# A change to a kernel

A Trainium2 kernel in raw Bass. Each change is traced through the code before it is run; then its result is given, and at the end why.

## The reference

~~~python
import numpy as np
import jax
import jax.numpy as jnp
def _softmax(x, axis=-1):
    return jax.nn.softmax(x, axis=axis)
def _gelu(x):
    return jax.nn.gelu(x, approximate=True)
def _silu(x):
    return jax.nn.silu(x)
def _sigmoid(x):
    return jax.nn.sigmoid(x)
def _layernorm(x, axis=-1, eps=1e-05):
    m = jnp.mean(x, axis=axis, keepdims=True)
    v = jnp.var(x, axis=axis, keepdims=True)
    return (x - m) / jnp.sqrt(v + eps)
def _scatter_add(tgt, idx, src, axis=0):
    return tgt.at[idx].add(src)
def _segment_sum(src, seg, n):
    return jax.ops.segment_sum(src, seg, n)
kernel_name = 'mk_gnn_resnorm_d2_gnn_r8_ef6e15'
def setup_inputs(seed: int=0):
    np.random.seed(seed)
    _w = jnp.asarray
    def _rec_inputs():
        import jax
        import jax.numpy as jnp
        _gk = jax.random.key(seed)
        x = -0.000202 + 1 * jax.random.normal(jax.random.fold_in(_gk, 1), (6250, 128), jnp.float32)
        _s = jax.random.randint(jax.random.fold_in(_gk, 2), (100000,), 0, 6250, jnp.int32)
        _d = jax.random.randint(jax.random.fold_in(_gk, 3), (100000,), 0, 6250, jnp.int32)
        _loop = jnp.arange(6250, dtype=jnp.int32)
        src = jnp.concatenate([_s, _d, _loop])
        dst = jnp.concatenate([_d, _s, _loop])
        _o = jnp.argsort(dst, stable=True)
        src = src[_o]
        dst = dst[_o]
        edge_type_8 = jax.random.randint(jax.random.fold_in(_gk, 13), (206250,), 0, 8, jnp.int32)
        edge_weight = jax.random.uniform(jax.random.fold_in(_gk, 14), (206250,), jnp.float32, 0.0, 0.999998)
        return (x, src, dst, edge_type_8, edge_weight)
    x, src, dst, edge_type_8, edge_weight = _rec_inputs()
    def _L0_gnn_setup():
        import jax, jax.numpy as jnp
        import numpy as np
        N_NODES = 6250
        N_EDGES = 100000
        IN_DIM = 128
        OUT_DIM = 128
        NUM_RELS = 8
        key = jax.random.key(seed)
        k_feat, k_rel, k_w, k_src, k_dst, k_rt = jax.random.split(key, 6)
        feat = jax.random.normal(k_feat, (N_NODES, IN_DIM), dtype=jnp.float32)
        limit = float(np.sqrt(6.0 / (IN_DIM + OUT_DIM)))
        rel_emb = jax.random.uniform(k_rel, (NUM_RELS, IN_DIM, OUT_DIM), dtype=jnp.float32, minval=-limit, maxval=limit)
        edge_weight = jax.random.uniform(k_w, (N_EDGES,), dtype=jnp.float32)
        src = jax.random.randint(k_src, (N_EDGES,), 0, N_NODES, dtype=jnp.int32)
        dst = jax.random.randint(k_dst, (N_EDGES,), 0, N_NODES, dtype=jnp.int32)
        rel_type = jax.random.randint(k_rt, (N_EDGES,), 0, NUM_RELS, dtype=jnp.int32)
        return {'feat': feat, 'rel_emb': rel_emb, 'edge_weight': edge_weight, 'src': src, 'dst': dst, 'rel_type': rel_type}
    _L0_gnn_all = _L0_gnn_setup()
    _L0_gnn_in = {k: v for k, v in _L0_gnn_all.items() if k in ('rel_emb',)}
    del _L0_gnn_all
    def _L1_gnn_setup():
        import jax, jax.numpy as jnp
        import numpy as np
        N_NODES = 6250
        N_EDGES = 100000
        DIM = 128
        BN_EPS = 1e-05
        key = jax.random.key(seed)
        ks = jax.random.split(key, 12)
        d = DIM
        s = 1.0 / np.sqrt(d)
        x = jax.random.normal(ks[0], (N_NODES, d), dtype=jnp.float32)
        edge_index = jax.random.randint(ks[1], (2, N_EDGES), 0, N_NODES, dtype=jnp.int64)
        W_msg = jax.random.uniform(ks[2], (d, d), jnp.float32, -s, s)
        b_msg = jax.random.uniform(ks[3], (d,), jnp.float32, -s, s)
        sa = 1.0 / np.sqrt(2 * d)
        W_att = jax.random.uniform(ks[4], (2 * d, 1), jnp.float32, -sa, sa)
        b_att = jax.random.uniform(ks[5], (1,), jnp.float32, -sa, sa)
        W_ih = jax.random.uniform(ks[6], (3 * d, d), jnp.float32, -s, s)
        b_ih = jax.random.uniform(ks[7], (3 * d,), jnp.float32, -s, s)
        W_hh = jax.random.uniform(ks[8], (3 * d, d), jnp.float32, -s, s)
        b_hh = jax.random.uniform(ks[9], (3 * d,), jnp.float32, -s, s)
        gamma = jnp.ones((d,), jnp.float32)
        beta = jnp.zeros((d,), jnp.float32)
        return {'x': x, 'edge_index': edge_index, 'W_msg': W_msg, 'b_msg': b_msg, 'W_att': W_att, 'b_att': b_att, 'W_ih': W_ih, 'b_ih': b_ih, 'W_hh': W_hh, 'b_hh': b_hh, 'gamma': gamma, 'beta': beta}
    _L1_gnn_all = _L1_gnn_setup()
    _L1_gnn_in = {k: v for k, v in _L1_gnn_all.items() if k in ('W_msg', 'b_msg', 'W_att', 'b_att', 'W_ih', 'b_ih', 'W_hh', 'b_hh', 'gamma', 'beta')}
    del _L1_gnn_all
    return {'x': x, 'src': src, 'dst': dst, 'edge_type_8': edge_type_8, 'edge_weight': edge_weight, 'L0_gnn_rel_emb': _L0_gnn_in['rel_emb'], 'L1_gnn_W_msg': _L1_gnn_in['W_msg'], 'L1_gnn_b_msg': _L1_gnn_in['b_msg'], 'L1_gnn_W_att': _L1_gnn_in['W_att'], 'L1_gnn_b_att': _L1_gnn_in['b_att'], 'L1_gnn_W_ih': _L1_gnn_in['W_ih'], 'L1_gnn_b_ih': _L1_gnn_in['b_ih'], 'L1_gnn_W_hh': _L1_gnn_in['W_hh'], 'L1_gnn_b_hh': _L1_gnn_in['b_hh'], 'L1_gnn_gamma': _L1_gnn_in['gamma'], 'L1_gnn_beta': _L1_gnn_in['beta']}
def reference(x, src, dst, edge_type_8, edge_weight, L0_gnn_rel_emb, L1_gnn_W_msg, L1_gnn_b_msg, L1_gnn_W_att, L1_gnn_b_att, L1_gnn_W_ih, L1_gnn_b_ih, L1_gnn_W_hh, L1_gnn_b_hh, L1_gnn_gamma, L1_gnn_beta):
    import jax
    import jax.numpy as jnp
    def _L0_gnn_ref(feat, rel_emb, edge_weight, src, dst, rel_type):
        import jax, jax.numpy as jnp
        import numpy as np
        N_NODES = 6250
        N_EDGES = 100000
        IN_DIM = 128
        OUT_DIM = 128
        NUM_RELS = 8
        src_feat = feat[src]
        num_rels = rel_emb.shape[0]
        msg = jnp.zeros((src_feat.shape[0], rel_emb.shape[2]), dtype=src_feat.dtype)
        for r in range(num_rels):
            mask = (rel_type == r)[:, None]
            msg = msg + jnp.where(mask, src_feat @ rel_emb[r], jnp.zeros((), dtype=src_feat.dtype))
        msg = msg * edge_weight[:, None]
        return jax.ops.segment_sum(msg, dst, num_segments=feat.shape[0])
    def _L1_gnn_ref(x, edge_index, W_msg, b_msg, W_att, b_att, W_ih, b_ih, W_hh, b_hh, gamma, beta):
        import jax, jax.numpy as jnp
        import numpy as np
        N_NODES = 6250
        N_EDGES = 100000
        DIM = 128
        BN_EPS = 1e-05
        num_nodes, d = x.shape
        src = edge_index[0]
        dst = edge_index[1]
        xs = x[src]
        xd = x[dst]
        att = jax.nn.sigmoid(xs @ W_att[:d] + xd @ W_att[d:] + b_att)
        messages = (xs @ W_msg + b_msg) * att
        aggregated = jax.ops.segment_sum(messages, dst, num_segments=num_nodes)
        gi = aggregated @ W_ih.T + b_ih
        gh = x @ W_hh.T + b_hh
        i_r, i_z, i_n = jnp.split(gi, 3, axis=1)
        h_r, h_z, h_n = jnp.split(gh, 3, axis=1)
        r = jax.nn.sigmoid(i_r + h_r)
        z = jax.nn.sigmoid(i_z + h_z)
        n = jnp.tanh(i_n + r * h_n)
        h_new = (1.0 - z) * n + z * x
        mean = jnp.mean(h_new, axis=0)
        var = jnp.var(h_new, axis=0)
        return gamma * (h_new - mean) * jax.lax.rsqrt(var + BN_EPS) + beta
    edge_index = jnp.stack([src, dst])
    x = _layernorm(x + _L0_gnn_ref(x, L0_gnn_rel_emb, edge_weight, src, dst, edge_type_8), axis=-1)
    x = _layernorm(x + _L1_gnn_ref(x, edge_index, L1_gnn_W_msg, L1_gnn_b_msg, L1_gnn_W_att, L1_gnn_b_att, L1_gnn_W_ih, L1_gnn_b_ih, L1_gnn_W_hh, L1_gnn_b_hh, L1_gnn_gamma, L1_gnn_beta), axis=-1)
    return x
_drawn_inputs = setup_inputs
def setup_inputs(seed=0):
    import zlib
    import numpy as np
    out = dict(_drawn_inputs(seed))
    spreads = {'L1_gnn_gamma': (1.0, 0.2), 'L1_gnn_beta': (0.0, 0.1)}
    factors = {'L1_gnn_b_ih': 4.217, 'L1_gnn_b_hh': 5.288}
    for name, (base, spread) in spreads.items():
        noise = np.random.default_rng([zlib.crc32(name.encode()), seed]).standard_normal(out[name].shape)
        drawn = base * np.exp(spread * noise) if base else spread * noise
        out[name] = jnp.asarray(drawn.astype(out[name].dtype))
    for name, factor in factors.items():
        out[name] = (out[name] * factor).astype(out[name].dtype)
    return out
~~~

## The kernel

This version passes the check below. Parts that the changes do not touch are left out, as marked.

~~~python
import concourse.bass as bass
from concourse import mybir
from contextlib import ExitStack
F32 = mybir.dt.float32
I32 = mybir.dt.int32
F16 = mybir.dt.float16
U32 = mybir.dt.uint32
ALU = mybir.AluOpType
ACT = mybir.ActivationFunctionType
AX = mybir.AxisListType
P = 128
NODES = 6250
FEAT = 128
RELS = 8
EDGES = 206250
EPS = 1e-5
TILES = 13
GROUP = TILES * P
GROUPS = -(-EDGES // GROUP)
LAST_EDGES = EDGES - (GROUPS - 1) * GROUP
SLOTS = 4
ROUNDS = GROUPS // SLOTS
WINDOW = 58
WINDOWS = -(-NODES // WINDOW)
BLOCKS = -(-NODES // P)
LAST_ROWS = NODES - (BLOCKS - 1) * P
PADDED = BLOCKS * P
SUM_COLS = PADDED + WINDOW
CHUNK = 448
CHUNKS = PADDED // CHUNK
MSG_ROW = FEAT + 1
MSG_ALL = FEAT + 2
PANEL = 8
PANELS = -(-GROUPS // PANEL)
LAST_PANEL = GROUPS - (PANELS - 1) * PANEL
CHUNK_BLOCKS = 7
COUNT_CHUNKS = BLOCKS // CHUNK_BLOCKS
BANK_BLOCKS = 8
BANKS = -(-BLOCKS // BANK_BLOCKS)
BANK_COLS = BANK_BLOCKS * WINDOW
PANEL_COLS = PANEL * WINDOW
TILE_WINDOW = 16
KEYS = BLOCKS * TILE_WINDOW
TILE_START = [min(max(round(P * NODES / EDGES * t) - 5, 0), WINDOW - TILE_WINDOW) for t in range(TILES)]
HOT_SLOTS = 4
WORDS = 6
ROWS_WORD = 4
COUNT_COLS = BLOCKS * WINDOW
NO_MATCH = -1.0
REL_TURN = 8
REL_TURNS = (BLOCKS - 1) // REL_TURN
BASE_TURN = 1
WORDS_TURN = 2
WORD_STORES = 4
QUAD = 4
QUAD_COLS = QUAD * P
QUADS = -(-BLOCKS // QUAD)
X1_BATCHES = ((0, 5), (5, 9), (9, QUADS))
AHEAD = X1_BATCHES[0][1]
OUT_BATCHES = ((0, 4), (4, 8), (8, 11), (11, QUADS))
assert TILE_START[-1] + TILE_WINDOW == WINDOW and PANELS % 2 == 0 and COUNT_CHUNKS * CHUNK_BLOCKS == BLOCKS
assert GROUPS % WORD_STORES == 0 and REL_TURNS * REL_TURN + 1 == BLOCKS and ROUNDS * SLOTS == GROUPS and (BLOCKS - 1) % 4 == 0 and CHUNKS * CHUNK == PADDED
def build(nc, x, src, dst, edge_type, edge_weight, rel_emb, w_msg, b_msg, w_att, b_att, w_ih, b_ih,
          w_hh, b_hh, gamma, beta, out):
    ctx = ExitStack()
    with ctx:
        def sb(name, shape, dt=F32):
            return ctx.enter_context(nc.sbuf_tensor(name, shape, dt))
        def sem(name):
            return ctx.enter_context(nc.semaphore(name))
        rel_table = nc.dram_tensor("rel_table", (NODES, RELS * FEAT), F32, kind="Internal").ap()
        rel_table_rows = rel_table.rearrange("n (r f) -> (n r) f", r=RELS)
        count_table = nc.dram_tensor("count_table", (GROUPS, P, COUNT_COLS), F16, kind="Internal").ap()
        edge_table = nc.dram_tensor("edge_table", (P, GROUPS * WORDS * TILES), I32, kind="Internal").ap()
        msg_table = nc.dram_tensor("msg_table", (NODES, MSG_ROW), F32, kind="Internal").ap()
        ident = sb("ident", [P, P])
# ... lines 77 to 95 left out
        nodes_t = node_space[:, 0:PADDED]
        sums_t = node_space[:, PADDED:]
        att_rows = sb("att_rows", [P, SUM_COLS])
        row_space = sb("row_space", [P, BLOCKS * MSG_ALL])
        node_rows = row_space[:, 0:PADDED]
# ... lines 101 to 151 left out
        psum = ctx.enter_context(nc.psum_tensor("psum", [P, 8, 512], F32))
# ... lines 153 to 187 left out
            def __init__(self, tag, slots):
                self.words_here = [sem(f"words_here_{tag}{s}") for s in range(slots)]
                self.rows_here = [sem(f"rows_here_{tag}{s}") for s in range(slots)]
                self.sigmoids_ready = sem(f"sigmoids_ready_{tag}")
                self.shifted = sem(f"shifted_{tag}")
                self.select_ready = sem(f"select_ready_{tag}")
                self.summed = sem(f"summed_{tag}")
                self.added = sem(f"added_{tag}")
# ... lines 196 to 227 left out
        n_input = sem("n_input")
# ... lines 229 to 236 left out
        y_scaled = sem("y_scaled")
        y_turned = sem("y_turned")
        y_copied = sem("y_copied")
        y_stats = sem("y_stats")
        out_dve = sem("out_dve")
# ... lines 242 to 244 left out
        def bank_width(c):
            return min(BANK_BLOCKS, BLOCKS - c * BANK_BLOCKS) * WINDOW
        def over_blocks(engine, body):
            with engine.Fori(0, (BLOCKS - 1) // 4) as r:
                for s in range(4):
                    body(r * 4 + s, r, s)
            body(BLOCKS - 1, (BLOCKS - 1) // 4, 0)
        def quad_blocks(q):
            return range(q * QUAD, min((q + 1) * QUAD, BLOCKS))
        def quad_cols(q):
            return slice(q * QUAD_COLS, min((q + 1) * QUAD_COLS, PADDED))
        def quad_width(q):
            return len(quad_blocks(q)) * P
        def quad_rows(array, q):
            rows = array[q * QUAD_COLS:min((q + 1) * QUAD_COLS, NODES), :]
            blocks = len(quad_blocks(q))
            return rows.rearrange("(b p) f -> p b f", b=blocks), P if blocks > 1 else LAST_ROWS
        def rel_turns(engine, body, first, end):
            with engine.Fori(first, end) as turn:
                for s in range(REL_TURN):
                    body(turn * REL_TURN + s, turn, s)
        def load_edges(engine, to, array, here):
            full = (GROUPS - 1) * GROUP
            engine.dma_start(to[0:GROUPS - 1, :],
                             array[0:full].rearrange("(g e) -> g e", e=GROUP)).then_inc(here, 16)
            engine.dma_start(to[GROUPS - 1:GROUPS, 0:LAST_EDGES],
                             array[full:EDGES].rearrange("(g e) -> g e", g=1)).then_inc(here, 16)
        def msg_block(i):
            return row_space[:, columns(i, MSG_ALL)]
        def columns(i, width):
            return slice(i * width, (i + 1) * width) if isinstance(i, int) else bass.ds(i * width, width)
        def by_case(engine, windows_fit, every):
            case_value = engine.value_load(case_i[0:1, 0:1], min_val=0, max_val=1)
            with engine.If(case_value < 1):
                windows_fit()
            with engine.Else():
                every()
        def over_panels(engine, body):
            with engine.Fori(0, PANELS // 2 - 1) as turn:
                for parity in range(2):
                    body(turn * 2 + parity, turn, parity, PANEL)
            body(PANELS - 2, PANELS // 2 - 1, 0, PANEL)
            body(PANELS - 1, PANELS // 2 - 1, 1, LAST_PANEL)
        WORD_COLS = WORDS * TILES
        def load_words(sp, g, s, here):
            sp.dma_start(words[:, s, :, :].rearrange("p w t -> p (w t)"),
                         edge_table[:, columns(g, WORD_COLS)]).then_inc(here, 16)
        @block.sync
        def _(sp):
            def load_x(turn, half):
                first = turn * REL_TURN + half * 4
                sp.wait_ge(x_turned, first + 4)
                sp.dma_start(x_slots[:, half * 4:half * 4 + 4, :],
                             x[bass.ds(first * P, 4 * P), :].rearrange("(b p) f -> p b f", b=4))\
                  .then_inc(x_here[half], 16)
            def store_rows(i, turn, s):
                sp.wait_ge(rel_copied, i + 3)
                rows = LAST_ROWS if isinstance(i, int) and i == BLOCKS - 1 else P
                sp.dma_start(rel_table[bass.ds(i * P, rows), :], table_slots[0:rows, s % 4, :])\
                  .then_inc(rel_stored[s % 4], 16)
# ... lines 305 to 323 left out
            def words_layer0():
                with sp.Fori(0, ROUNDS) as r:
                    for s in range(SLOTS):
                        g = r * SLOTS + s
                        sp.wait_ge(one_window.added, g + 1)
                        load_words(sp, g, s, one_window.words_here[s])
            def words_all(layer):
                sems = all_windows[layer]
                def run():
                    with sp.Fori(0, GROUPS) as g:
                        sp.wait_ge(sems.added, g * WINDOWS + 1)
                        load_words(sp, g, 0, sems.words_here[0])
                return run
            by_case(sp, words_layer0, words_all(0))
            def counts_layer1():
                for s in range(2):
                    sp.wait_ge(counts_stored[s], 16 * (2 * ROUNDS + 1))
                def load_counts(k, turn, parity, groups):
                    for c in range(COUNT_CHUNKS):
                        sp.wait_ge(factors_ready, k * BLOCKS + (c + 1) * CHUNK_BLOCKS)
                        cols = slice(c * CHUNK_BLOCKS * WINDOW, (c + 1) * CHUNK_BLOCKS * WINDOW)
                        counts_from = count_table[bass.ds(k * PANEL, groups), :, cols]
                        sp.dma_start(counts[:, c, 0:groups, :], counts_from.rearrange("g p n -> p g n"))\
                          .then_inc(counts_here[c], 16)
                over_panels(sp, load_counts)
            def tables_layer1():
                sp.wait_ge(msg_biased, QUADS)
                def store_messages(i, r, s):
                    rows = LAST_ROWS if isinstance(i, int) and i == BLOCKS - 1 else P
                    sp.dma_start(msg_table[bass.ds(i * P, rows), :], msg_block(i)[0:rows, 0:MSG_ROW])\
                      .then_inc(msg_stored[s], 16)
                over_blocks(sp, store_messages)
                words_all(1)()
            by_case(sp, counts_layer1, tables_layer1)
            for q in range(QUADS):
                sp.wait_ge(out_dve, q + 1)
                sp.wait_ge(out_act, min(q + 1, QUADS - 1))
                to, partitions = quad_rows(out, q)
                sp.dma_start(to, node_rows[0:partitions, quad_cols(q)].rearrange("p (b f) -> p b f", f=FEAT))\
                  .then_inc(out_stored, 16)
            sp.wait_ge(out_stored, 16 * QUADS)
        @block.gpsimd
        def _(pool):
            pool.memset(ident[:, :], 0.0).then_inc(ident_made, 1)
            pool.memset(ones[:, :], 1.0).then_inc(consts_made, 1)
            pool.memset(eps[:, :], EPS).then_inc(consts_made, 1)
# ... lines 370 to 388 left out
            pool.dma_start(w_hh_rows[:, :, :], w_hh.rearrange("(g p) f -> p g f", p=P)).then_inc(weights_here, 16)
            pool.dma_start(b_ih_c[:, :], b_ih.rearrange("(g p) -> p g", p=P), allow_slow_non_contiguous=True).then_inc(weights_here, 16)
            pool.dma_start(b_hh_c[:, :], b_hh.rearrange("(g p) -> p g", p=P), allow_slow_non_contiguous=True).then_inc(weights_here, 16)
            pool.dma_start(gamma_c[:, :], gamma.rearrange("(p a) -> p a", a=1)).then_inc(weights_here, 16)
            pool.dma_start(beta_c[:, :], beta.rearrange("(p a) -> p a", a=1)).then_inc(weights_here, 16)
# ... lines 394 to 409 left out
            pool.wait_ge(words_stored, 16 * WORD_STORES)
            pool.memset(sums_t[:, :], 0.0).then_inc(sums_clear, 1)
            def gather_group(table, width, plane, s, rows_here):
                pool.sem_inc(gathers_begun, 1)
                for t in range(TILES):
                    pool.indirect_dma_start(
                        out=gathered[:, s, t, 0:width], out_offset=None, in_=table,
                        in_offset=bass.IndirectOffsetOnAxis(ap=words[:, s, plane, t:t + 1].bitcast(U32),
                                                            axis=0)).then_inc(rows_here, 16)
            def gather_layer0():
                sems = one_window
                with pool.Fori(0, ROUNDS) as r:
                    for s in range(SLOTS):
                        pool.wait_ge(sems.words_here[s], (r + 1) * 16)
                        gather_group(rel_table_rows, FEAT, ROWS_WORD, s, sems.rows_here[s])
            def gather_all(layer, table, width):
                sems = all_windows[layer]
                def run():
                    with pool.Fori(0, GROUPS) as g:
                        pool.wait_ge(sems.words_here[0], (g + 1) * 16)
                        gather_group(table, width, ROWS_WORD + layer, 0, sems.rows_here[0])
                return run
# ... lines 432 to 436 left out
            def clear_sums(q):
                pool.wait_ge(rows_added, q + 3)
                last_col = SUM_COLS if q == QUADS - 1 else quad_cols(q).stop
                pool.memset(sums_t[:, q * QUAD_COLS:last_col], 0.0).then_inc(sums_clear, 1)
            def bias_messages(q):
                blocks = quad_blocks(q)
                pool.wait_ge(msg_copied, blocks[-1] // 2 + 3)
                rows = row_space[:, blocks[0] * MSG_ALL:(blocks[-1] + 1) * MSG_ALL]\
                    .rearrange("p (b m) -> p b m", b=len(blocks))
                pool.tensor_add(rows, rows, table_bias[:, :].rearrange("p (b m) -> p b m", b=1)
                                .broadcast_to((P, len(blocks), MSG_ALL))).then_inc(msg_biased, 1)
# ... lines 448 to 453 left out
            def q_windows():
                def fill(k, turn, parity, groups):
                    pool.wait_ge(sigmoids_ready, (k + 1) * BLOCKS)
                    for i in range(groups):
                        base = pool.value_load(base_row[0:1, bass.ds(k * PANEL + PANEL + i, 1)], min_val=0,
                                               max_val=NODES - 1)
                        last = pool.tensor_copy(q_panel[:, parity, i * WINDOW:(i + 1) * WINDOW],
                                                att_rows[:, bass.ds(base, WINDOW)])
                    last.then_inc(q_ready, 1)
                pool.wait_ge(att_copied, QUADS + 2)
                pool.wait_ge(att_end_clear, 1)
                over_panels(pool, fill)
            def gather_messages():
                for s in range(4):
                    pool.wait_ge(msg_stored[s], 16 * ((BLOCKS - 1) // 4 + (2 if s == 0 else 1)))
                gather_all(1, msg_table, MSG_ROW)()
            by_case(pool, q_windows, gather_messages)
        @block.scalar
        def _(act):
# ... lines 473 to 483 left out
            def copy_xt(i, turn, s):
                act.wait_ge(x_turned, i + 9)
                act.wait_ge(rel_mm, i + 1)
                nc.scalar.activation(xt_slots[:, s % 2, :], psum[:, 2 + s % 2, 0:P], ACT.Copy)\
                  .then_inc(xt_copied, 1)
            def evacuate(i, turn, s):
                act.wait_ge(rel_mm, i + 3)
                act.wait_ge(rel_stored[s % 4], (turn * 2 + s // 4 + 1) * 16)
                nc.scalar.activation(table_slots[:, s % 4, :].rearrange("p (h m) -> p h m", h=2),
                                     psum[:, 4 + 2 * (s % 2):6 + 2 * (s % 2), :], ACT.Copy)\
                  .then_inc(rel_copied, 1)
            def both(i, turn, s):
                copy_xt(i + 1, turn, (s + 1) % REL_TURN)
                evacuate(i, turn, s)
            copy_xt(0, 0, 0)
            rel_turns(act, both, 0, WORDS_TURN)
            for t in range(TILES):
                act.wait_ge(edges_turned, t + 1)
                nc.scalar.activation(
                    edge_words[:, :, ROWS_WORD:WORDS, t].rearrange("p g w -> p w g"),
                    psum[:, 2 + t % 2, 0:256].rearrange("p (w g) -> p w g", w=2)[:, :, 0:GROUPS],
                    ACT.Copy).then_inc(words_act, 1)
            rel_turns(act, both, WORDS_TURN, REL_TURNS)
            evacuate(BLOCKS - 1, REL_TURNS, 0)
# ... lines 508 to 521 left out
            def nothing():
                act.nop()
# ... lines 524 to 533 left out
            def deviations(n, batch):
                blocks = slice(batch[0] * QUAD, min(batch[1] * QUAD, BLOCKS))
                act.wait_ge(norm_step[n], 5)
                nc.scalar.activation(norm[:, 5, blocks], norm[:, 4, blocks], ACT.Sqrt, bias=eps[:, 0:1])\
                  .then_inc(std_ready[n], 1)
            def copy_att(q):
                act.wait_ge(att_mm, q + 1)
                nc.scalar.activation(att_rows[:, quad_cols(q)], psum[:, 6 + q % 2, 0:quad_width(q)], ACT.Copy)\
                  .then_inc(att_copied, 1)
            def copy_messages(q):
                for i in quad_blocks(q)[::2]:
                    act.wait_ge(msg_mm, i // 2 + 1)
                    cols = min(2, BLOCKS - i) * MSG_ALL
                    nc.scalar.activation(row_space[:, i * MSG_ALL:i * MSG_ALL + cols],
                                         psum[:, 4 + i // 2 % 2, 0:cols], ACT.Copy).then_inc(msg_copied, 1)
            for q in range(QUADS):
                for n, batch in enumerate(X1_BATCHES):
# ... lines 551 to 558 left out
            copy_att(QUADS - 1)
            act.wait_ge(att_copied, QUADS + 2)
            act.wait_ge(att_end_clear, 1)
            def sigmoids_layer1():
                act.wait_ge(msg_biased, QUADS)
                def squash(k, turn, parity, groups):
                    act.wait_ge(q_ready, k + 1)
                    for b in range(BLOCKS):
                        act.wait_ge(factors_used, k * BLOCKS + b + 1)
                        nc.scalar.activation(factors[:, b % CHUNK_BLOCKS, 0:groups * WINDOW],
                                             q_panel[:, parity, 0:groups * WINDOW], ACT.Sigmoid,
                                             bias=msg_rows[:, b, FEAT:MSG_ROW]).then_inc(sigmoids_ready, 1)
                over_panels(act, squash)
            def sigmoids_all():
                sems = all_windows[1]
                with act.Fori(0, GROUPS) as g:
                    with act.Fori(0, WINDOWS) as w:
                        act.wait_ge(sems.rows_here[0], (g + 1) * (16 * TILES))
                        act.wait_ge(sems.added, g * WINDOWS + w + 1)
                        for t in range(TILES):
                            last = nc.scalar.activation(
                                select[:, 0, t, :], att_rows[:, bass.ds(w * WINDOW, WINDOW)],
                                ACT.Sigmoid, bias=gathered[:, 0, t, FEAT:MSG_ROW])
                        last.then_inc(sems.sigmoids_ready, 1)
            by_case(act, sigmoids_layer1, sigmoids_all)
            def gates(j, half):
                act.wait_ge(gates_mm, j + 1)
                act.wait_ge(h_ready, j + 1)
                for gate in range(2):
                    nc.scalar.activation(gru[:, half, gate, :], psum[:, 4 * half + gate, 0:CHUNK],
                                         ACT.Sigmoid, bias=gate_bias[:, gate:gate + 1]).then_inc(rz_ready, 1)
                act.wait_ge(n_input, j + 3)
                nc.scalar.activation(gru[:, half, 3, :], gru[:, half, 2, :], ACT.Tanh, bias=b_ih_c[:, 2:3])\
                  .then_inc(n_ready, 1)
            with act.Fori(0, CHUNKS // 2) as r:
                for half in (1, 0):
                    gates(r * 2 + 1 - half, half)
            act.wait_ge(bn_step, 1)
            nc.scalar.activation(bn[:, 2:3], bn[:, 1:2], ACT.Sqrt, bias=eps[:, 0:1]).then_inc(bn_std, 1)
            act.wait_ge(bn_ready, 1)
            def scale_h(q):
                nc.scalar.activation(sums_t[:, quad_cols(q)], sums_t[:, quad_cols(q)], ACT.Identity,
                                     bias=bn[:, 6:7], scale=bn[:, 4:5]).then_inc(y_scaled, 1)
            def out_rows(n):
                first, end = OUT_BATCHES[n]
                deviations(len(X1_BATCHES) + n, OUT_BATCHES[n])
                act.wait_ge(norm_step[len(X1_BATCHES) + n], 7)
                for q in range(first, end):
                    for i in quad_blocks(q)[1::2]:
                        last = nc.scalar.activation(node_rows[:, columns(i, P)], node_rows[:, columns(i, P)],
                                                    ACT.Identity, bias=norm[:, 1, i:i + 1],
                                                    scale=norm[:, 6, i:i + 1])
                    if len(quad_blocks(q)) > 1:
                        last.then_inc(out_act, 1)
            scale_h(0)
            scale_h(1)
            for q in range(QUADS):
                if q + 2 < QUADS:
                    scale_h(q + 2)
                act.wait_ge(y_turned, q + 1)
                nc.scalar.activation(node_rows[:, quad_cols(q)], psum[:, q % 4, 0:quad_width(q)], ACT.Copy)\
                  .then_inc(y_copied, 1)
                for n, (first, end) in enumerate(OUT_BATCHES):
                    if q == min(end + 1, QUADS - 1):
                        out_rows(n)
        @block.tensor
        def _(pe):
            pe.sem_inc(rel_mm, 2)
            pe.sem_inc(x_turned, REL_TURN)
            pe.sem_inc(one_window.summed, 2)
            pe.sem_inc(hot_used, HOT_SLOTS)
            pe.sem_inc(factors_used, CHUNK_BLOCKS)
            def turn_x(i, turn, s):
                pe.wait_ge(x_here[s // 4], (turn + 1) * 16)
                pe.wait_ge(xt_copied, i + 1)
                nc.tensor.transpose(psum[:, 2 + s % 2, 0:P], x_slots[:, s, :], ident[:, :])\
                  .then_inc(x_turned, 1)
            def multiply_x(i, turn, s):
                pe.wait_ge(xt_copied, i + 3)
                pe.wait_ge(rel_copied, i + 1)
                for half in range(2):
                    last = nc.tensor.matmul(psum[:, 4 + 2 * (s % 2) + half, :], xt_slots[:, s % 2, :],
                                            rel_w[:, 4 * half:4 * half + 4, :].rearrange("p r o -> p (r o)"),
                                            start=True, stop=True)
                last.then_inc(rel_mm, 1)
            def both(i, turn, s):
                turn_x(i + 1, turn + (s + 1) // REL_TURN, (s + 1) % REL_TURN)
                multiply_x(i, turn, s)
# ... lines 647 to 652 left out
            for n in range(2):
                last = nc.tensor.matmul(psum[:, 0, n * GROUPS:(n + 1) * GROUPS], ones[0:GROUPS, :],
                                        diag[0:GROUPS, n, :], start=True, stop=True)
            last.then_inc(base_spread, 1)
            rel_turns(pe, both, BASE_TURN, WORDS_TURN)
# ... lines 658 to 683 left out
            def sum_group(s, half, bank, sems):
                for t in range(TILES):
                    last = nc.tensor.matmul(psum[:, bank, 0:WINDOW], gathered[:, s, t, 0:FEAT],
                                            select[:, half, t, :], start=(t == 0), stop=(t == TILES - 1))
                last.then_inc(sems.summed, 1)
# ... lines 689 to 701 left out
            def count_tile(t, slot):
                for c in range(BANKS):
                    blocks = min(BANK_BLOCKS, BLOCKS - c * BANK_BLOCKS)
                    to = psum[:, 1 + c, 0:BANK_COLS].rearrange("p (h w) -> p h w", h=BANK_BLOCKS)
                    keys = slice(c * BANK_BLOCKS * TILE_WINDOW, (c * BANK_BLOCKS + blocks) * TILE_WINDOW)
                    last = nc.tensor.matmul(
                        to[:, 0:blocks, TILE_START[t]:TILE_START[t] + TILE_WINDOW], lo_hot[:, slot, :],
                        key_hot[:, slot, keys].rearrange("p (h w) -> p h w", h=blocks),
                        start=(t == 0), stop=(t == TILES - 1), skip_group_check=True)
                last.then_inc(hot_used, 1)
            def products_layer1():
                pe.wait_ge(msg_biased, QUADS)
                def multiply(k, turn, parity, groups):
                    pe.wait_ge(panel_added, k * PANEL + 1)
                    for b in range(BLOCKS):
                        pe.wait_ge(factors_ready, (k + 1) * BLOCKS + b + 1)
                        nc.tensor.matmul(psum[:, parity, 0:groups * WINDOW], msg_rows[:, b, 0:FEAT],
                                         factors[:, b % CHUNK_BLOCKS, 0:groups * WINDOW],
                                         start=(b == 0), stop=(b == BLOCKS - 1)).then_inc(factors_used, 1)
                over_panels(pe, multiply)
            def sum_all(layer):
                sems = all_windows[layer]
                def run():
                    with pe.Fori(0, GROUPS) as g:
                        with pe.Fori(0, WINDOWS) as w:
                            pe.wait_ge(sems.rows_here[0], (g + 1) * (16 * TILES))
                            pe.wait_ge(sems.select_ready, g * WINDOWS + w + 1)
                            sum_group(0, 0, 0, sems)
                return run
            by_case(pe, products_layer0, sum_all(0))
            def turn_quad(q, bank, blocks_from):
                for n, i in enumerate(quad_blocks(q)):
                    last = nc.tensor.transpose(psum[:, bank, n * P:(n + 1) * P],
                                               blocks_from[:, columns(i, P)], ident[:, :])
                return last
            pe.wait_ge(sweep_done[0], 2)
            def turn_sums(q):
                pe.wait_ge(rows_added, q + 1)
                turn_quad(q, q % 2, sums_t).then_inc(sums_turned, 1)
            def multiply_x1(q):
                pe.wait_ge(x1_copied, q + 3)
                pe.wait_ge(att_copied, q + 1)
                nc.tensor.matmul(psum[:, 6 + q % 2, 0:quad_width(q)], att_dst_rep[:, :],
                                 nodes_t[:, quad_cols(q)], start=True, stop=True).then_inc(att_mm, 1)
                for i in quad_blocks(q):
                    pair = i // 2
                    if i % 2 == 0:
                        pe.wait_ge(msg_copied, pair + 1)
                    last = nc.tensor.matmul(
                        psum[:, 4 + pair % 2, i % 2 * MSG_ALL:(i % 2 + 1) * MSG_ALL],
                        nodes_t[:, columns(i, P)], table_w[:, :], start=True, stop=True)
                    if i % 2 == 1 or i == BLOCKS - 1:
                        last.then_inc(msg_mm, 1)
            pe.wait_ge(rep_ready, 1)
            for q in range(AHEAD):
                turn_sums(q)
            for q in range(QUADS):
                if q + AHEAD < QUADS:
                    turn_sums(q + AHEAD)
                pe.wait_ge(x1_rows_ready, q + 1)
                pe.wait_ge(x1_copied, q + 1)
                turn_quad(q, 2 + q % 2, node_rows).then_inc(x1_turned, 1)
                if q >= 1:
                    multiply_x1(q - 1)
            multiply_x1(QUADS - 1)
            by_case(pe, products_layer1, sum_all(1))
            def gate_products(j, half, first):
                pe.wait_ge(n_input, j + 1)
                cols = bass.ds(j * CHUNK, CHUNK)
                for gate in range(3):
                    nc.tensor.matmul(psum[:, 4 * half + gate, 0:CHUNK], w_hh_t[:, gate, :], nodes_t[:, cols],
                                     start=True, stop=(gate == 2))
                if first:
                    pe.wait_ge(sweep_done[1], 1)
                for gate in range(2):
                    nc.tensor.matmul(psum[:, 4 * half + gate, 0:CHUNK], w_ih_t[:, gate, :], sums_t[:, cols],
                                     start=False, stop=True)
                nc.tensor.matmul(psum[:, 4 * half + 3, 0:CHUNK], w_ih_t[:, 2, :], sums_t[:, cols],
                                 start=True, stop=True).then_inc(gates_mm, 1)
            gate_products(0, 1, True)
            gate_products(1, 0, False)
            with pe.Fori(1, CHUNKS // 2) as r:
                for half in (1, 0):
                    gate_products(r * 2 + 1 - half, half, False)
            for q in range(QUADS):
                pe.wait_ge(y_scaled, q + 1)
                pe.wait_ge(y_copied, q + 1)
                for n, i in enumerate(quad_blocks(q)):
                    to = psum[:, q % 4, n * P:(n + 1) * P]
                    nc.tensor.matmul(to, nodes_t[:, columns(i, P)], ident[:, :], start=True, stop=False)
                    last = nc.tensor.matmul(to, sums_t[:, columns(i, P)], ident[:, :], start=False, stop=True)
                last.then_inc(y_turned, 1)
        @block.vector
        def _(dve):
            v = nc.vector
            dve.sem_inc(rows_added, 2)
            dve.sem_inc(msg_copied, 2)
            dve.sem_inc(att_copied, 2)
            dve.sem_inc(h_ready, 2)
            dve.sem_inc(n_input, 2)
            dve.sem_inc(y_copied, 4)
            dve.sem_inc(one_window.select_ready, 2)
            dve.sem_inc(one_window.added, SLOTS)
            dve.sem_inc(factors_ready, BLOCKS)
            dve.sem_inc(panel_added, 1)
            for layer in range(2):
                dve.sem_inc(all_windows[layer].added, 1)
            tail = slice(LAST_EDGES, GROUP)
            v.memset(x_rows[:, (QUADS - 1) * QUAD_COLS:PADDED], 0.0).then_inc(x_pads_clear, 1)
            v.memset(table_bias[:, MSG_ROW:MSG_ALL], 0.0).then_inc(bias_clear, 1)
            v.memset(raw_dst_big.bitcast(I32)[96:P, tail], 1 << 20).then_inc(pads_set, 1)
            v.memset(raw_dst.bitcast(I32)[96:P, tail], int(NO_MATCH)).then_inc(pads_set, 1)
            v.memset(raw_src[96:P, tail], 0.0).then_inc(pads_set, 1)
            v.memset(raw_type[96:P, tail], 0.0).then_inc(pads_set, 1)
            v.memset(raw_weight[96:P, tail], 0.0).then_inc(pads_set, 1)
            g = slice(0, GROUPS)
            steps = [0]
            def step(*instructions):
                for instruction in instructions:
                    instruction.then_inc(prep_step, 1)
                steps[0] += len(instructions)
                dve.wait_ge(prep_step, steps[0])
            def tiles(raw):
                return raw[g, :].rearrange("g (t e) -> g t e", t=TILES)
            starts = tile_starts[g, :]
            dve.wait_ge(dst_here, 4 * 16)
# ... lines 828 to 838 left out
            dve.wait_ge(ident_made, 2)
            v.tensor_scalar(diag[g, 0, :], ident[g, g], group_lo, None, ALU.mult).then_inc(diag_ready, 1)
            v.tensor_scalar(diag[g, 1, :], ident[g, g], miss[g, TILES:TILES + 1], None, ALU.mult)\
             .then_inc(diag_ready, 1)
# ... lines 843 to 884 left out
            def select_tile(layer, t, s, half, places):
                if layer == 0:
                    return v.tensor_scalar(select[:, half, t, :], window_iota[:, :], places[:, t:t + 1],
                                           words_f[:, s, 1, t:t + 1], ALU.is_equal, ALU.mult)
                return v.scalar_tensor_tensor(select[:, half, t, :], window_iota[:, :], places[:, t:t + 1],
                                              select[:, half, t, :], ALU.is_equal, ALU.mult)
            def add_window(entry, columns_from, added, done):
                base = dve.value_load(base_row[0:1, bass.ds(entry, 1)], min_val=0, max_val=NODES - 1)
                dve.wait_ge(added, done)
                to = sums_t[:, bass.ds(base, WINDOW)]
                v.tensor_add(to, to, columns_from).then_inc(added, 1)
            def layer0():
                sems = one_window
                def select_group(g, r, s):
                    dve.wait_ge(sems.words_here[s], (r + 1) * 16)
                    dve.wait_ge(sems.summed, g + 1)
                    for t in range(TILES):
                        last = select_tile(0, t, s, s % 2, words_f[:, s, 0, :])
                    last.then_inc(sems.select_ready, 1)
                def group(g, r, s, select_next):
                    if select_next:
                        select_group(g + 1, r + (s + 1) // SLOTS, (s + 1) % SLOTS)
                    for t in range(TILES):
                        slot = (s * TILES + t) % HOT_SLOTS
                        dve.wait_ge(hot_used, g * TILES + t + 1)
                        v.tensor_scalar(key_hot[:, slot, :], key_iota, words_f[:, s, 2, t:t + 1],
                                        None, ALU.is_equal)
                        v.tensor_scalar(lo_hot[:, slot, :], key_iota[:, 0:P],
                                        words_f[:, s, 3, t:t + 1], None, ALU.is_equal).then_inc(hot_ready, 1)
                    dve.wait_ge(sems.summed, g + 3)
                    add_window(g + PANEL, psum[:, 0, 0:WINDOW], sems.added, g + SLOTS)
# ... lines 916 to 924 left out
                def scale(k, turn, parity, groups):
                    for b in range(BLOCKS):
                        c = b // CHUNK_BLOCKS
                        factor = factors[:, b % CHUNK_BLOCKS, 0:groups * WINDOW]\
                            .rearrange("p (g w) -> p g w", g=groups)
                        cols = slice(b % CHUNK_BLOCKS * WINDOW, (b % CHUNK_BLOCKS + 1) * WINDOW)
                        if b % CHUNK_BLOCKS == 0:
                            dve.wait_ge(counts_here[c], (k + 1) * 16)
                        dve.wait_ge(sigmoids_ready, (k + 2) * BLOCKS + b + 1)
                        v.tensor_mul(factor, factor, counts[:, c, 0:groups, cols]).then_inc(factors_ready, 1)
                        if b in range(3, 3 + 2 * PANEL, 2):
                            add_before(k, (b - 3) // 2, 1 - parity)
                def add_before(k, i, bank):
                    if i == 0:
                        dve.wait_ge(factors_used, k * BLOCKS + CHUNK_BLOCKS)
                    add_window(k * PANEL + i, psum[:, bank, i * WINDOW:(i + 1) * WINDOW], panel_added,
                               k * PANEL + i + 1)
# ... lines 942 to 944 left out
            def sweep_all(layer):
                sems = all_windows[layer]
                def run():
                    with dve.Fori(0, GROUPS) as g:
                        with dve.Fori(0, WINDOWS) as w:
# ... lines 950 to 962 left out
                            to = sums_t[:, bass.ds(w * WINDOW, WINDOW)]
                            v.tensor_add(to, to, psum[:, 0, 0:WINDOW]).then_inc(sems.added, 1)
                return run
            dve.wait_ge(consts_cast, 3)
# ... lines 967 to 969 left out
            def quad_stats(q, done):
                for i in quad_blocks(q):
                    last = v.bn_stats(stats[:, i, :], node_rows[:, columns(i, P)])
                last.then_inc(done, 1)
            def add_rows(q):
                dve.wait_ge(sums_turned, q + 1)
                v.tensor_add(node_rows[:, quad_cols(q)], x_rows[:, quad_cols(q)],
                             psum[:, q % 2, 0:quad_width(q)]).then_inc(rows_added, 1)
                dve.wait_ge(rows_added, q + 3)
                quad_stats(q, row_stats)
            def normalisers(n, first, end, quads_done):
                sems = norm_step[n]
                b = slice(first * QUAD, min(end * QUAD, BLOCKS))
                dve.wait_ge(quads_done, end)
                v.tensor_add(norm[:, 1, b], stats[:, b, 1], stats[:, b, 4]).then_inc(sems, 1)
                v.tensor_sub(norm[:, 2, b], stats[:, b, 1], stats[:, b, 4]).then_inc(sems, 1)
                v.tensor_add(norm[:, 3, b], stats[:, b, 2], stats[:, b, 5]).then_inc(sems, 1)
                dve.wait_ge(sems, 3)
                v.tensor_scalar(norm[:, 0, b], norm[:, 1, b], 0.5, None, ALU.mult)
                v.tensor_scalar(norm[:, 3, b], norm[:, 3, b], 1.0 / FEAT, None, ALU.mult)
                v.scalar_tensor_tensor(norm[:, 7, b], norm[:, 2, b], 0.25, norm[:, 2, b], ALU.mult, ALU.mult)\
                 .then_inc(sems, 1)
                dve.wait_ge(sems, 4)
                v.tensor_add(norm[:, 4, b], norm[:, 7, b], norm[:, 3, b]).then_inc(sems, 1)
                dve.wait_ge(std_ready[n], 1)
                v.reciprocal(norm[:, 6, b], norm[:, 5, b]).then_inc(sems, 1)
                dve.wait_ge(sems, 6)
                v.scalar_tensor_tensor(norm[:, 1, b], norm[:, 0, b], -1.0, norm[:, 6, b], ALU.mult, ALU.mult)\
                 .then_inc(sems, 1)
            def x1_rows(q):
                for i in quad_blocks(q):
                    last = v.tensor_scalar(node_rows[:, columns(i, P)], node_rows[:, columns(i, P)],
                                           norm[:, 0, i:i + 1], norm[:, 6, i:i + 1],
                                           ALU.subtract, ALU.mult)
                last.then_inc(x1_rows_ready, 1)
# ... lines 1005 to 1015 left out
            v.memset(att_rows[:, PADDED:SUM_COLS], 0.0).then_inc(att_end_clear, 1)
            dve.wait_ge(sums_clear, 1 + QUADS)
            by_case(dve, layer1, sweep_all(1))
            dve.drain().then_inc(sweep_done[1], 1)
            def input_gate(j, half):
                slot = gru[:, half, :, :]
                dve.wait_ge(rz_ready, j * 2 + 2)
                v.scalar_tensor_tensor(slot[:, 4, :], psum[:, 4 * half + 2, 0:CHUNK], b_hh_c[:, 2:3],
                                       slot[:, 0, :], ALU.add, ALU.mult).then_inc(n_step, 1)
                dve.wait_ge(n_step, j + 1)
                v.tensor_add(slot[:, 2, :], slot[:, 4, :], psum[:, 4 * half + 3, 0:CHUNK]).then_inc(n_input, 1)
            def update(j, half, valid):
                cols = bass.ds(j * CHUNK, CHUNK)
                slot = gru[:, half, :, :]
                dve.wait_ge(n_ready, j + 1)
                v.tensor_sub(slot[:, 5, :], nodes_t[:, cols], slot[:, 3, :]).then_inc(h_step, 1)
                dve.wait_ge(h_step, j * 2 + 1)
                v.tensor_mul(slot[:, 5, :], slot[:, 5, :], slot[:, 1, :]).then_inc(h_step, 1)
                dve.wait_ge(h_step, j * 2 + 2)
                v.tensor_add(sums_t[:, cols], slot[:, 5, :], slot[:, 3, :]).then_inc(h_ready, 1)
                dve.wait_ge(h_ready, j + 3)
                v.bn_stats(bn_stats[:, columns(j, 1), :].rearrange("p i s -> p (i s)"),
                           sums_t[:, bass.ds(j * CHUNK, valid)]).then_inc(h_stats, 1)
            input_gate(0, 1)
            with dve.Fori(0, CHUNKS // 2 - 1) as r:
                for half in (1, 0):
                    input_gate(r * 2 + 2 - half, 1 - half)
                    update(r * 2 + 1 - half, half, CHUNK)
            input_gate(CHUNKS - 1, 0)
            update(CHUNKS - 2, 1, CHUNK)
            update(CHUNKS - 1, 0, NODES - (CHUNKS - 1) * CHUNK)
            dve.wait_ge(h_stats, CHUNKS)
            v.bn_aggr(bn[:, 0:2], bn_stats[:, :, :].rearrange("p j s -> p (j s)")).then_inc(bn_step, 1)
            dve.wait_ge(bn_std, 1)
            v.reciprocal(bn[:, 3:4], bn[:, 2:3]).then_inc(bn_step, 1)
            dve.wait_ge(bn_step, 2)
            v.tensor_mul(bn[:, 4:5], bn[:, 3:4], gamma_c[:, :]).then_inc(bn_step, 1)
            dve.wait_ge(bn_step, 3)
            v.tensor_mul(bn[:, 5:6], bn[:, 0:1], bn[:, 4:5]).then_inc(bn_step, 1)
            dve.wait_ge(bn_step, 4)
            v.tensor_sub(bn[:, 6:7], beta_c[:, :], bn[:, 5:6]).then_inc(bn_ready, 1)
            for n, (first, end) in enumerate(OUT_BATCHES):
                for q in range(first, end):
                    dve.wait_ge(y_copied, q + 5)
                    quad_stats(q, y_stats)
                normalisers(len(X1_BATCHES) + n, first, end, y_stats)
                dve.wait_ge(norm_step[len(X1_BATCHES) + n], 7)
                for q in range(first, end):
                    for i in quad_blocks(q)[::2]:
                        last = v.tensor_scalar(node_rows[:, columns(i, P)], node_rows[:, columns(i, P)],
                                               norm[:, 0, i:i + 1], norm[:, 6, i:i + 1],
                                               ALU.subtract, ALU.mult)
                    last.then_inc(out_dve, 1)
INPUTS = ["x", "src", "dst", "edge_type_8", "edge_weight", "L0_gnn_rel_emb", "L1_gnn_W_msg",
          "L1_gnn_b_msg", "L1_gnn_W_att", "L1_gnn_b_att", "L1_gnn_W_ih", "L1_gnn_b_ih",
          "L1_gnn_W_hh", "L1_gnn_b_hh", "L1_gnn_gamma", "L1_gnn_beta"]
def kernel(**inputs):
    import numpy as np
    import concourse.bacc as bacc
    from concourse import mybir as mb
    from concourse.bass_utils import run_bass_kernel_spmd
    nc = bacc.Bacc("TRN2", target_bir_lowering=False, num_devices=1)
    arrays, args = {}, []
    for name in INPUTS:
        a = np.ascontiguousarray(inputs[name])
        arrays[f"in_{name}"] = a
        args.append(nc.dram_tensor(f"in_{name}", a.shape, mb.dt.from_np(a.dtype), kind="ExternalInput").ap())
    out = nc.dram_tensor("out", (NODES, FEAT), F32, kind="ExternalOutput").ap()
    build(nc, *args, out)
    result = run_bass_kernel_spmd(nc, [arrays], core_ids=[0])
    return result.results[0]["out"]
~~~

## The check

Each version is built for the chip and then run in the instruction-level simulator with its race detector on. The run must end, and the outputs must be finite and agree with the reference within bounds. A version can fail by a data race, a semaphore race, a deadlock, NaN or inf, wrong values, a read of memory that it has not written, or a refusal by the build. The simulator fills memory that was never written with NaN and refuses most reads of bytes that still belong to an earlier tile.

## Change 1, to the kernel above

~~~diff
--- before.py
+++ after.py
@@ -269,6 +269,8 @@
                              array[0:full].rearrange("(g e) -> g e", e=GROUP)).then_inc(here, 16)
             engine.dma_start(to[GROUPS - 1:GROUPS, 0:LAST_EDGES],
                              array[full:EDGES].rearrange("(g e) -> g e", g=1)).then_inc(here, 16)
+        def y_bank(q):
+            return (q + 4) % 8
         def msg_block(i):
             return row_space[:, columns(i, MSG_ALL)]
         def columns(i, width):
@@ -616,7 +618,7 @@
                 if q + 2 < QUADS:
                     scale_h(q + 2)
                 act.wait_ge(y_turned, q + 1)
-                nc.scalar.activation(node_rows[:, quad_cols(q)], psum[:, q % 4, 0:quad_width(q)], ACT.Copy)\
+                nc.scalar.activation(node_rows[:, quad_cols(q)], psum[:, y_bank(q), 0:quad_width(q)], ACT.Copy)\
                   .then_inc(y_copied, 1)
                 for n, (first, end) in enumerate(OUT_BATCHES):
                     if q == min(end + 1, QUADS - 1):
@@ -783,14 +785,21 @@
             with pe.Fori(1, CHUNKS // 2) as r:
                 for half in (1, 0):
                     gate_products(r * 2 + 1 - half, half, False)
+            def y_part(q, blocks_from, first):
+                for n, i in enumerate(quad_blocks(q)):
+                    last = nc.tensor.matmul(psum[:, y_bank(q), n * P:(n + 1) * P], blocks_from[:, columns(i, P)],
+                                            ident[:, :], start=first, stop=not first, skip_group_check=True)
+                return last
+            for q in range(8):
+                if q % 4 == 0:
+                    pe.wait_ge(n_input, CHUNKS + 1 + q // 4)
+                y_part(q, nodes_t, True)
             for q in range(QUADS):
                 pe.wait_ge(y_scaled, q + 1)
-                pe.wait_ge(y_copied, q + 1)
-                for n, i in enumerate(quad_blocks(q)):
-                    to = psum[:, q % 4, n * P:(n + 1) * P]
-                    nc.tensor.matmul(to, nodes_t[:, columns(i, P)], ident[:, :], start=True, stop=False)
-                    last = nc.tensor.matmul(to, sums_t[:, columns(i, P)], ident[:, :], start=False, stop=True)
-                last.then_inc(y_turned, 1)
+                y_part(q, sums_t, False).then_inc(y_turned, 1)
+                if 8 <= q + 6 < QUADS:
+                    pe.wait_ge(y_copied, q - 1)
+                    y_part(q + 6, nodes_t, True)
         @block.vector
         def _(dve):
             v = nc.vector
@@ -799,7 +808,6 @@
             dve.sem_inc(att_copied, 2)
             dve.sem_inc(h_ready, 2)
             dve.sem_inc(n_input, 2)
-            dve.sem_inc(y_copied, 4)
             dve.sem_inc(one_window.select_ready, 2)
             dve.sem_inc(one_window.added, SLOTS)
             dve.sem_inc(factors_ready, BLOCKS)
@@ -1056,7 +1064,7 @@
             v.tensor_sub(bn[:, 6:7], beta_c[:, :], bn[:, 5:6]).then_inc(bn_ready, 1)
             for n, (first, end) in enumerate(OUT_BATCHES):
                 for q in range(first, end):
-                    dve.wait_ge(y_copied, q + 5)
+                    dve.wait_ge(y_copied, q + 1)
                     quad_stats(q, y_stats)
                 normalisers(len(X1_BATCHES) + n, first, end, y_stats)
                 dve.wait_ge(norm_step[len(X1_BATCHES) + n], 7)
~~~

### Trace

1. The hunks in order.
 - Hunk 1 adds `y_bank(q)`, which returns `(q + 4) % 8`, a PSUM bank index.
 - Hunk 2 makes the ACT copy into `node_rows` read `psum[:, y_bank(q), ...]` instead of bank `q % 4`.
 - Hunk 3 (PE) adds `y_part`, which holds one half of the product. A prologue runs the `nodes_t` half of quads 0 to 7 behind `n_input`. The main loop runs the `sums_t` half, then prepares quad q+6 behind `y_copied`. The wait `y_copied, q + 1` and the adjacent start/accumulate pair per block are gone.
 - Hunk 4 drops `dve.sem_inc(y_copied, 4)`.
 - Hunk 5 changes the DVE wait from `q + 5` to `q + 1`.

2. Constants. BLOCKS = 49, PADDED = 6272, CHUNKS = 14, QUADS = 13. Quads 0 to 11 have four blocks and quad 12 has one. A quad of four blocks fills 4 * 128 = 512 fp32 columns, exactly one bank. Banks: q=0..3 give 4..7, q=4..7 give 0..3, q=8..11 give 4..7, q=12 gives 0.

3. Does the prologue enter banks that the gate phase still uses? `gate_products(j, half)` writes banks `4 * half + gate` and `4 * half + 3`. Even j has half 1 (banks 4-7) and odd j has half 0 (banks 0-3). `n_input` begins at 2 and rises by one per `input_gate`.
 - At q=0 the wait is 15, so 13 gates are done, j=0..12. The last user of banks 4-7 is j=12. Its ACT reads are behind it, because `dve.wait_ge(rz_ready, j * 2 + 2)` precedes the DVE reads. Its bank 6 read precedes `dve.wait_ge(n_step, j + 1)`, and its bank 7 read carries the `n_input` increment.
 - At q=4 the wait is 16, so j=13 is done and banks 0-3 are free.
 - While j=13 is being read in banks 0-3, PE writes only banks 4-7. No collision.

4. Are the operands ready? In the gate phase `nodes_t` is only read, by `gate_products` and by `update`, so the early read meets no writer in the printed lines. `sums_t` is rewritten by `scale_h`, and every `sums_t` half waits for `y_scaled, q + 1`. `ident` has long been in use. SBUF operands and PSUM outputs are legal for TensorE, and each output is 128 columns in one bank.

5. Reuse of banks in the main loop. The test `8 <= q + 6 < QUADS` holds for q=2..6.
 - q=2: wait `y_copied` ≥ 1, so the copy of quad 0 is done; it prepares quad 8 in bank 4, quad 0's bank.
 - q=4: wait ≥ 3, so quad 2 is copied; it prepares quad 10 in bank 6.
 - q=6: wait ≥ 5, so quad 4 is copied; it prepares quad 12 in bank 0.
 Every quad 8..12 is prepared before its `sums_t` half. ACT copies only after `y_turned, q + 1`, and PE is then on another bank.

6. Do the counts of `y_copied` agree? Only ACT increments it now, 13 times in order. DVE's `q + 1` means that quad q was copied, as `q + 5` did above the removed 4. The PE wait q-1 likewise counts plain copies. One engine makes the increments, so no other increment can meet a wait.

7. Is there a cycle? PE at q=2 needs copy 0, which needs `y_turned` 1 from q=0. ACT at q needs `y_turned` q+1, and PE at q needs `y_scaled` q+1, which ACT issued two quads earlier. `out_rows(0)` runs at ACT's q=5, after its copy. It needs statistics of quads 0-3, for which DVE needs `y_copied` up to 4. The last batch runs at q=12 after all copies. The prologue's PE waits need DVE's `input_gate(13, 0)`, which precedes any need for y. No cycle.

8. Do the partial sums survive between the two halves? By the Trainium skill's PSUM page, a matmul with `first_mm` clears the written bits, not the data, of the whole 2 KiB bank over every quadrant it writes. A later matmul without that flag overwrites where the bit is clear and adds where it is set. Here `start=first` is that flag.
 The outputs cover 128 partitions, so all four quadrants are touched.

9. Quad 0, bank 4, prologue `y_part(0, nodes_t, True)`:
 - n=0: start, columns 0-127 written, bits set there.
 - n=1: start, all bits of bank 4 cleared, columns 128-255 written and set. Columns 0-127 keep data with clear bits.
 - n=2: the same, only columns 256-383 set.
 - n=3: the same, only columns 384-511 set.
 Then `y_part(0, sums_t, False)`:
 - n=0: bits clear, so it overwrites columns 0-127 with the transposed `sums_t`; the `nodes_t` term is lost.
 - n=1 and n=2: overwritten likewise.
 - n=3: bits set, so `nodes_t + sums_t` results, as wanted.

10. Did the earlier form have this? It ran start then accumulate on one block before the next block's start, so each clear came after that block's sum was complete. The split removes that adjacency. `count_tile` in the same kernel leans on the same bank-wide clear: at t=0 it starts over 16-column windows, and later tiles reach other columns with `start=False`.

11. Middle and last trips. Quad 8 is prepared at q=2 in bank 4 with four starts, and its accumulation at q=8 again overwrites blocks 32, 33 and 34. Quad 12 has one block and one start, so block 48 is right. Twelve quads lose three blocks each: 36 blocks of 49.

12. Does anything catch this earlier? `skip_group_check=True` is passed, as in `count_tile`, so the simulator's group check is off for these matmuls. The overwritten data is finite, so `quad_stats` and the square root see ordinary variances; no NaN arises. The writes are all in order on TensorE.

13. Size of the error. The output rows should be layernorm of x1 + the batch-normalised h. For 36 blocks they become layernorm of the batch-normalised h alone. x1 has unit variance per row, comparable with the other term, so the difference is of order one, far beyond rounding.

14. Weighing. Bank reuse, semaphore counts and progress all close in steps 3 to 7. The fault of steps 8 to 11 is certain on every schedule. The forecast is that the run ends cleanly with finite, wrong outputs in three blocks of every full quad.

Verdict before the run: it gives wrong values (chance of passing: 4 in 100).

### Result

The version gave wrong values.

~~~text
output 0 (6250, 128): relative error 3.106e-01 (under 2e-2 is asked for); farthest at (3370, 35): 1.617112636566162 for -0.893342912197113
~~~

## Trying a fix

Steps 8 to 11 found this fault. Row 3370 of the message lies in block 26, which is n=2 of quad 6 in bank 2, one of the three blocks per full quad whose `nodes_t` term is lost. The repair tried gives each bank a single `start`.

~~~diff
--- before.py
+++ after.py
@@ -789,5 +789,5 @@
                 for n, i in enumerate(quad_blocks(q)):
                     last = nc.tensor.matmul(psum[:, y_bank(q), n * P:(n + 1) * P], blocks_from[:, columns(i, P)],
-                                            ident[:, :], start=first, stop=not first, skip_group_check=True)
+                                            ident[:, :], start=(first and n == 0), stop=not first, skip_group_check=True)
                 return last
             for q in range(8):
~~~

Block n=0 clears the whole bank across all four quadrants. Blocks n=1 to 3 then find clear bits, overwrite their own columns and set them, so each `sums_t` product adds. Old gate values or a copied quad's values are never added to, since every prepared bank gets its one start. Semaphores, banks and order stay as traced. The remaining risk is a race or count that the wrong values hid, and steps 3 to 7 make that small. Chance of passing: 94 in 100.

The patched version passed the check.

The run confirms that one `start` per bank, on block n=0, restores the sums; the patched version was not run on a chip. The patch cures the fault. It adds no wait and gives up nothing of the change: the early `nodes_t` half and the eight-bank rotation stay. No other printed place needs the same mend.

## Why change 1 failed

The PSUM page of the Trainium skill decides the case: on trn2 a starting matmul clears the written bits, not the data, of the whole 2 KiB bank over the quadrants it writes, and a later matmul without start overwrites where the bit is clear. The replaced code started and accumulated each block before the next start, so no clear fell between the halves. By that page a chip clears the bits the same way and raises no error, so the failing version's results would be wrong too; it was not run there.

The trace in hindsight. The forecast was right. Steps 8 and 9 decided it, applying the bank-wide clear to the four starts; step 11 counted 36 lost blocks, which recounts correctly. The result agrees with steps 3 to 7, which found bank reuse, counts and progress sound: the run ended with only wrong values, and the patched version passed with those lines unchanged. Step 13 estimated a difference of order one, and the message's farthest element differs by about 2.51.

To carry over. When start/accumulate pairs of several column blocks in one PSUM bank are split into a pass of starts and a later pass of accumulates, check on trn2 that no start into the same bank and quadrants falls between another block's start and its last accumulate, since it clears that block's bits. One start, on the first matmul into the bank, is enough where it covers every quadrant that the later blocks write.
